# A change to a kernel

A Trainium2 kernel in raw Bass. Each change is traced through the code before it is run; then its result is given, and at the end why.

## The kernel

This version passes the check below. Parts that the changes do not touch are left out, as marked.

~~~python
from contextlib import ExitStack
import concourse.bass as bass
from concourse import mybir
F32 = mybir.dt.float32
F32R = mybir.dt.float32r
F16 = mybir.dt.float16
BF16 = mybir.dt.bfloat16
ALU = mybir.AluOpType
ACT = mybir.ActivationFunctionType
AX_X = mybir.AxisListType.X
P = 128
EPS = 1e-6
QUANT_EPS = 1e-5
ROUND = 12582912.0
def build(nc, x, cond, w, out):
    B, S, D = x.shape
    C = cond.shape[1]
    F = w["gate_w"].shape[0]
    H = 16
    DH = D // H
    SCALE = (H / D) ** 0.5
    KD = D // P
    KF = F // P
    TT = S // P
# ... lines 25 to 30 left out
    NCH = 2 * KF
    HALF = S // 2
    STEPS = 2 * H
# ... lines 34 to 36 left out
    GROUP = 4
# ... lines 38 to 41 left out
    T_OP = (T_OT + 3, T_OT + 4)
    T_SQ2, T_XN2, T_XT2, T_H2, T_HH2, T_HL2 = [T_OT + n for n in (6, 7, 8, 9, 10, 10)]
# ... lines 44 to 50 stand in the diff
    NG = H // GROUP
    KINDS = ("attn_gamma_w", "attn_beta_w", "ffn_gamma_w", "ffn_beta_w", "norm_w", "attn_alpha_w", "ffn_alpha_w")
    NSC = 5
    with ExitStack() as ctx:
        def sb(name, shape, dt=F32):
            return ctx.enter_context(nc.sbuf_tensor(name, shape, dt))
# ... lines 57 to 64 left out
        x2_d = nc.dram_tensor("x2_d", (B, S, D), F32).ap()
        wqkv = [sb(f"wqkv{i}", [P, KD, 3 * D], F32R) for i in range(2)]
# ... lines 67 to 73 stand in the diff
        half_pow = sb("half_pow", [P, TT], F32)
        condr = sb("condr", [B, C])
        condT = sb("condT", [C, B])
        p32 = sb("p32", [P, NP_BUF, 2 * S])
# ... lines 78 to 82 left out
        cur = sb("cur", [P, 2, NSC * KD])
        wabs = sb("wabs", [P, 1])
        wmean = sb("wmean", [P, 1])
        winv = sb("winv", [P, 1])
        wdeq = sb("wdeq", [P, 1])
        xa = sb("xa", [P, TT, D])
        xr = sb("xr", [P, TT, D])
        x1 = sb("x1", [P, TT, D])
        al = sb("al", [P, 3 * D])
        arow = al[0:B, :]
        obrow = xr[0:B, 0, :]
# ... lines 94 to 103 stand in the diff
        negmax = sb("negmax", [P, H, TT])
# ... lines 105 to 110 left out
        th = sb("th", [P, 2, HALF])
        ug = sb("ug", [P, 2, HALF])
        xt = [t[:, :, :].rearrange("p n t -> p (n t)") for t in (th, ug)]
        xn_flat = xn[:, :, :].rearrange("p t d -> p (t d)")
# ... lines 115 to 148 stand in the diff
        xa_load xr_load al_load sq1 ms1 rs1 xn1 xt1 h32_1 hh1 hl1
        qk_mm qk_h qk_r qk_m qk_l v_mm v_h parts0_st parts1_st v_st stack0_ld stack1_ld v0_ld v1_ld
# ... lines 151 to 159 left out
        def need(eng, name, per, b, k):
            v = b * per + k
            if isinstance(v, int) and (v <= 0 or b >= B):
                return
            eng.wait_ge(s[name], v)
# ... lines 165 to 169 left out
        def run_pipeline(eng, iteration):
            for i in range(-1, B + 1):
                iteration(i, i >= 1, 0 <= i < B, i + 1 < B)
        def timeline(i, prev, here, prep):
            there = (prep, here, prev)
            def at(z, t):
                return [i + 1 - t // STEPS] if t % STEPS == z and there[t // STEPS] else []
            def stream(z, t0):
                third = next(n for n in range(3) if t0 <= z + n * STEPS < t0 + STEPS)
                return [(i + 1 - third, z + third * STEPS - t0)] if there[third] else []
# ... lines 180 to 190 stand in the diff
                     [t[:, :, :].rearrange("p k n -> p (k n)")[:, 512 * g:512 * g + 512] for t in dst])
                    for g in range(len(tiles) // 4)]
        def cols(raw):
            return lambda r, k: raw[:, r, k * P:(k + 1) * P]
        WG = (groups(cols(raw_qkvo), 3 * KD, KD, wqkv)
# ... lines 196 to 202 stand in the diff
        @block.sync
        def _(sp):
            def need_sp(name, per, b, k):
                need(sp, name, per, b, k)
                past(sp, b)
            sp.dma_start(condr[:, :], cond).then_inc(s["cond_load"], 16)
# ... lines 209 to 222 left out
                need_sp("st_mm", 2 * STEPS, b - 1, HT * 4 * (tile + 1))
# ... lines 224 to 229 left out
                need_sp("pv_mm", NG * KT, b - 1, NG * KT // 2 * (tile + 1))
# ... lines 231 to 241 left out
            def store_parts(b, j):
                need_sp("qk_l", 2 * KD, b, j + 1)
                sp.dma_start(parts_d[bass.ds(b, 1), j % 2, :, (j // 2) * P:(j // 2 + 1) * P, :].rearrange("o n p t -> p (o n) t"),
                             qk3[:, j % 2, :, :]).then_inc(s[f"parts{j % 2}_st"], 16)
            def store_x2(b):
                need_sp("x2_", 2, b, 2)
# ... lines 248 to 257 stand in the diff
                    sp.dma_start(xa[:, :, :], rows_of(x, nxt)).then_inc(s["xa_load"], 16)
                if not isinstance(i, int) or i >= 2:
                    store_x2(i - 2)
                if prev:
                    need_sp("x1_", 2, last, 0)
                    sp.dma_start(xr[:, :, :], rows_of(x, last)).then_inc(s["xr_load"], 16)
# ... lines 264 to 274 left out
                if prep:
# ... lines 276 to 282 left out
                    sp.dma_start(v_d[bass.ds(nxt, 1), :, :, :, :].rearrange("o p t h w -> p (o t h w)"), v3[:, :, :, :]).then_inc(s["v_st"], 16)
                    v_load(nxt, 0)
                if here:
                    shift(i, 3)
# ... lines 287 to 311 stand in the diff
        def _(pool):
            pool.memset(ident[:, :], 0.0).then_inc(s["ident_set"], 1)
            pool.memset(ident_bf[:, :], 0.0).then_inc(s["ident_set"], 1)
# ... lines 315 to 340 left out
            def a_low(b, n):
                need(pool, "ah", NCH, b, n + 1)
                need(pool, "y_mm", NCH, b, n - 1)
                pool.tensor_tensor(a2[1][:, n % 2, :], a32[:, n % 2, :], a2[0][:, n % 2, :].bitcast(F32), ALU.subtract).then_inc(s["a_lo"], 1)
            def iteration(i, *there):
                at, stream = timeline(i, *there)
                for z in range(STEPS):
                    for b in at(z, T_SQ1):
                        rstd(b, 1)
                    for b in at(z, T_SQ2):
# ... lines 351 to 357 stand in the diff
                        h_lo(b, 2, hs)
# ... lines 359 to 361 left out
                    if isinstance(i, int) and i == -1 and z == T_V[1] + 3:
                        pool.wait_ge(s["wt_lo"], len(WG))
                        pool.wait_ge(s["qk_l"], 2 * KD)
                        pool.memset(kst[KROWS:KROWS + NPART, :, :], 1.0).then_inc(s["kones"], 1)
# ... lines 366 to 397 stand in the diff
                for g, (_, dst) in enumerate(gs):
                    act.wait_ge(s[t_sem], g + 1)
                    act.copy(dst[0], wbank[g % 4][:, :]).then_inc(s[hi_sem], 1)
# ... lines 401 to 414 left out
            def o_out(b, g):
                need(act, "pv_mm", NG * KT, b, KT * (g + 1))
                need(act, "o_tr", NG, b, g)
                act.copy(oraw[:, :], pvb[:, :]).then_inc(s["o_raw"], 1)
            def tanh(b, n):
                need(act, "gh_mm", NCH, b, n + 1)
# ... lines 421 to 427 stand in the diff
                act.copy(a2[0][:, n % 2, :], a32[:, n % 2, :]).then_inc(s["ah"], 1)
            def qk_high(b, j):
                need(act, "qk_mm", 2 * KD, b, j + 1)
                need(act, f"parts{j % 2}_st", 16 * KD, b, 16 * (j // 2))
                act.copy(qk3[:, j % 2, 0, :], gen[QK_BANK[j]][:, :]).then_inc(s["qk_h"], 1)
            def v_high(b, j):
                need(act, "v_mm", TT // 2, b, j + 1)
                need(act, "v_st", 16, b, 0)
                act.copy(v3[:, 2 * j:2 * j + 2, :, 0:DH], gen[V_BANK[j]][:, :].rearrange("p (t h d) -> p t h d", t=2, h=H)).then_inc(s["v_h"], 1)
            def qk_middle(b, j):
                need(act, "qk_r", 2 * KD, b, j + 1)
                act.copy(qk3[:, j % 2, 1, :], rest[j]).then_inc(s["qk_m"], 1)
            def o_high(b):
# ... lines 441 to 447 stand in the diff
                    for b, m in stream(z, T_PV + 1):
# ... lines 449 to 453 left out
                    for j, t in enumerate(T_V):
                        for b in at(z, t + 1):
# ... lines 456 to 462 stand in the diff
                        for b in at(z, t + 2):
# ... lines 464 to 478 left out
                    for b in at(z, T_HH2):
# ... lines 480 to 506 stand in the diff
            dve.tensor_copy(condT[:, :], gen[0][0:C, 0:B]).then_inc(s["cond_tc"], 1)
            dve.wait_ge(s["cw_t"], 1)
            n_cwT = len(KINDS) * D
            dve.tensor_copy(p32_flat[0:C, n_cw:n_cw + n_cwT], core_flat[0:C, 0:n_cwT]).then_inc(s["cw_tc"], 1)
# ... lines 511 to 519 left out
            def split_lo(gs, hi_sem, lo_sem):
                for g, (_, dst) in enumerate(gs):
                    dve.wait_ge(s[hi_sem], g + 1)
                    dve.tensor_tensor(dst[1], wbank[g % 4][:, :], dst[0].bitcast(F32), ALU.subtract).then_inc(s[lo_sem], 1)
# ... lines 524 to 529 left out
            def affine(b, i, gamma, beta, c):
                for k in range(KD):
                    need(dve, f"xt{i}", KD, b, k + 1)
                    scale = cur[:, c, gamma * KD + k:gamma * KD + k + 1]
# ... lines 534 to 540 left out
            def scaled(name, to, src, col):
                dve.tensor_tensor(tiles(to), tiles(src[:, :]),
                                  al[:, col:col + D].unsqueeze(1).broadcast_to([P, 2, D]), ALU.mult).then_inc(s[name], 1)
# ... lines 544 to 557 left out
            def heads_out(b, g):
# ... lines 559 to 565 left out
                dve.tensor_tensor(o[:, :, g * GROUP * DH:(g + 1) * GROUP * DH].rearrange("p q (h d) -> p q h d", d=DH), pv[:, :, :, 0:DH],
                                  orec[:, :, :].unsqueeze(3).broadcast_to([P, TT, GROUP, DH]), ALU.mult).then_inc(s["o_norm"], 1)
            def qk_rest(b, j):
                need(dve, "qk_h", 2 * KD, b, j + 1)
                dve.tensor_tensor(rest[j], gen[QK_BANK[j]][:, :], qk3[:, j % 2, 0, :], ALU.subtract).then_inc(s["qk_r"], 1)
# ... lines 571 to 577 stand in the diff
                    need(dve, "xr_load", 16, b, 16)
# ... lines 579 to 595 stand in the diff
                need(dve, "y_mm", NCH, b, KF * (c + 1))
# ... lines 597 to 617 stand in the diff
                    for c in range(2):
                        for b in at(z, T_DOWN[KF * (c + 1) - 1] + 1):
                            second_residual(b, c)
                    for b, m in stream(z, T_PV + 2):
                        if m % (2 * KT) == 2 * KT - 1:
                            heads_out(b, m // (2 * KT))
# ... lines 624 to 636 stand in the diff
                        dve.tensor_copy(cur[:, 0, :].unsqueeze(2), table[:, :, bass.ds(b, 1)]).then_inc(s["cur_set"], 1)
# ... lines 638 to 652 left out
                        o_low(b)
# ... lines 654 to 678 stand in the diff
                dve.tensor_reduce(q[0], hb[t % 2], AX_X, ALU.max, apply_absolute_value=True).then_inc(s["amax"], 1)
                need(dve, "amax", TT, b, t + 1)
                dve.tensor_scalar(q[1], q[0], QUANT_EPS, 1.0 / 127.0, ALU.max, ALU.mult).then_inc(s["qscale"], 1)
                need(dve, "qscale", 3 * TT, b, 3 * t + 1)
                dve.reciprocal(q[2], q[1]).then_inc(s["qscale"], 1)
                dve.tensor_scalar(q[3], q[1], wmean[:, 0:1], None, ALU.mult).then_inc(s["qscale"], 1)
                need(dve, "qscale", 3 * TT, b, 3 * t + 3)
                need(dve, "qi_", TT, b, t - 1)
                dve.tensor_scalar(q32[t % 2], hb[t % 2], q[2], ROUND, ALU.mult, ALU.add).then_inc(s["q32_"], 1)
            def q_copy(b, t):
                need(dve, "q_t", TT, b, t + 1)
                need(dve, "d_mm", TT, b, t - 1)
                dve.tensor_scalar(qT[t % 2], qt_bank, 127.0, -128.0, ALU.min, ALU.max).then_inc(s["q_tc"], 1)
            def finish(b, t):
# ... lines 693 to 718 stand in the diff
                passes = [(l[a], r[c]) for l, r in terms for a, c in ((0, 0), (0, 1), (1, 0))]
                for i, (l, r) in enumerate(passes):
                    last = pe.matmul(out_, l, r, start=start and i == 0, stop=stop and i == len(passes) - 1, **kw)
                return last
# ... lines 723 to 739 left out
            def transpose_weights(gs, t_sem, lo_sem):
                for g, (src, _) in enumerate(gs):
                    if gs is WG and g == 4 * KD * KD // 4:
                        pe.wait_ge(s["raw_ffn_load"], 16 * 3)
                    if g >= 4:
                        pe.wait_ge(s[lo_sem], g - 3)
                    for i, a in enumerate(src):
                        last = pe.transpose(wbank[g % 4][:, i * P:(i + 1) * P], a, ident[:, :])
                    last.then_inc(s[t_sem], 1)
# ... lines 749 to 758 left out
            def col(pair, k, a, n):
                return [t[:, k, a:a + n] for t in pair]
# ... lines 761 to 770 left out
            def scores(b, m):
                g, kt, pair = m // (2 * KT), m % (2 * KT) // 2, m % 2
# ... lines 773 to 810 left out
            def turn_o(b):
                need(pe, "o_norm", NG, b, NG)
                need(pe, "a_", NCH, b, 0)
# ... lines 814 to 820 stand in the diff
                    need(pe, "ol", KD, b, KD)
                if c == 1:
# ... lines 823 to 829 stand in the diff
                c, j = n // KF, n % KF
# ... lines 831 to 839 stand in the diff
                c, j = n // KF, n % KF
# ... lines 841 to 846 left out
                for t in range(2):
                    last = exact(gen[Y_BANK][:, t * D:(t + 1) * D],
# ... lines 849 to 868 stand in the diff
                    if not turned:
# ... lines 870 to 909 left out
                            swiglu_down(b, n)
# ... lines 911 to 935 stand in the diff
                    last = pe.transpose(qt_bank[:, j * P:(j + 1) * P], qi[t % 2][:, j * P:(j + 1) * P], ident_bf[:, :])
                last.then_inc(s["q_t"], 1)
# ... lines 938 to 960 stand in the diff
_INS = ["x", "cond_256"] + ["L0_cond_" + n for n in _L0] + ["L1_cond_" + n for n in _L1]
# ... lines 962 to 976 left out
~~~

## The check

Each version is built for the chip and then run in the instruction-level simulator with its race detector on. The run must end, and the outputs must be finite and agree with the reference within bounds. A version can fail by a data race, a semaphore race, a deadlock, NaN or inf, wrong values, a read of memory that it has not written, or a refusal by the build. The simulator fills memory that was never written with NaN and refuses most reads of bytes that still belong to an earlier tile.

## Change 1, to the kernel above

~~~diff
--- before.py
+++ after.py
@@ -44,7 +44,10 @@
     T_GH = [T_OT + 13 + n - (n > 5) for n in range(NCH)]
     T_DOWN = [t + 2 for t in T_GH]
     T_BIAS = T_OT + 17
-    Z_TERN = 4
+    Z_TERN = 10
+    Z_UP = 29
+    Z_TILES = 30
+    T_SLOTS = 2
     assert T_DOWN[-1] + 1 < 3 * STEPS
     KT = S // P
     NP_BUF = 6
@@ -67,7 +70,7 @@
         wo = [sb(f"wo{i}", [P, KD, D], F32R) for i in range(2)]
         wgh = [sb(f"wgh{i}", [P, KD, 2 * F], F32R) for i in range(2)]
         wout = [sb(f"wout{i}", [P, KF, D], F32R) for i in range(2)]
-        wup = wgh
+        wdown = sb("wdown", [P, KF, D], BF16)
         ident = sb("ident", [P, P], F32)
         ident_bf = sb("ident_bf", [P, P], BF16)
         ones = sb("ones", [P, P], F32)
@@ -94,10 +97,12 @@
         xn = sb("xn", [P, TT, D])
         stat = sb("stat", [P, 2, 3, TT])
         h32 = sb("h32", [P, KD, S])
+        hp_at = nc.sbuf_base
         hp = [sb(f"hp{i}", [P, KD, S], F32R) for i in range(2)]
         hs = [sb(f"hs{i}", [P, KD, S], F32R) for i in range(2)]
         qk3 = sb("qk3", [P, 2, NPART, S], BF16)
         v3 = sb("v3", [P, TT, H, VW])
+        stack_at = nc.sbuf_base
         qst = sb("qst", [P, H, S], BF16)
         kst = sb("kst", [P, H, S], BF16)
         vst = sb("vst", [P, TT, H, VW])
@@ -115,34 +120,46 @@
         rest = xt + [xn_flat[:, 0:S], xn_flat[:, S:2 * S]]
         a32 = sb("a32", [P, 2, HALF])
         a2 = [sb(f"a2{i}", [P, 2, HALF], F32R) for i in range(2)]
-        wdown = vst[:, :, :, :].rearrange("p t h w -> p (t h w)").bitcast(BF16)[:, 0:KF * D].rearrange("p (k n) -> p k n", n=D)
-        ge = p32
-        hb = [qst[:, 4 * i:4 * i + 4, :].bitcast(F32).rearrange("p a b -> p (a b)") for i in range(2)]
-        q32 = [qst[:, 8 + 4 * i:12 + 4 * i, :].bitcast(F32).rearrange("p a b -> p (a b)") for i in range(2)]
-        qi = [kst[:, 2 * i:2 * i + 2, :].rearrange("p a b -> p (a b)") for i in range(2)]
-        qT = [kst[:, 4 + 2 * i:6 + 2 * i, :].rearrange("p a b -> p (a b)") for i in range(2)]
+        wup = [nc.alloc_sbuf_tensor_at(f"wup{n}", [P, KD, 2 * F], F32R, offset=stack_at + n * H * S * 2) for n in range(2)]
+        raw_hp = nc.alloc_sbuf_tensor_at("raw_hp", [P, 2 * KD * S], F32, offset=hp_at)
+        v3_flat = v3[:, :, :, :].rearrange("p t h w -> p (t h w)")
+        vst_all = vst[:, :, :, :].rearrange("p t h w -> p (t h w)")
+        raw_up = [v3_flat.rearrange("p (n i) -> p n i", i=D), raw_hp[:, :].rearrange("p (n i) -> p n i", i=D)]
+        raw_down = v3_flat[:, 0:KD * F]
+        tern = raw_hp[:, 0:KD * F // 2].bitcast(BF16)
+        tiles_p32 = [p32[:, n, :] for n in range(NP_BUF)]
+        ge = tiles_p32[0].rearrange("p (c t) -> p c t", c=2)
+        hb, q32 = tiles_p32[1:3], tiles_p32[3:5]
+        xn_b = tiles_p32[5].rearrange("p (t d) -> p t d", d=D)
+        xr_b = vst_all[:, 0:TT * D].rearrange("p (t d) -> p t d", d=D)
+        x1_b = vst_all[:, TT * D:2 * TT * D].rearrange("p (t d) -> p t d", d=D)
+        h32_b = qk3[:, :, :, :].rearrange("p a n t -> p (a n t)")[:, 0:2 * KD * S].bitcast(F32).rearrange("p (k t) -> p k t", k=KD)
+        qi = [v3_flat.bitcast(BF16)[:, F * n:F * (n + 1)] for n in range(2)]
+        qT = [v3_flat.bitcast(BF16)[:, F * (2 + n):F * (3 + n)] for n in range(2)]
         qs = sb("qs", [P, TT, 4])
         stage_q = qst[:, :, :].rearrange("p h t -> p (h t)").bitcast(F32)
         stage_k = kst[:, :, :].rearrange("p h t -> p (h t)").bitcast(F32)
         raw_qkvo = stage_q[:, 0:4 * KD * D].rearrange("p (n i) -> p n i", i=D)
         raw_out = stage_q[:, 4 * KD * D:4 * KD * D + KD * F].rearrange("p (n i) -> p n i", i=F)
         raw_gh = stage_k.rearrange("p (n i) -> p n i", i=D)
-        raw_up = stage_q.rearrange("p (n i) -> p n i", i=D)
-        raw_down = stage_k[:, 0:KD * F]
-        tern_t = stage_k[:, KD * F:2 * KD * F]
-        tern = tern_t.bitcast(BF16)[:, 0:KD * F]
         core = ps("core", [P, 4, 512])
         smb = [core[:, n, :] for n in range(2)]
         stb = [core[:, 2 + n, :] for n in range(2)]
         core_flat = core[:, :, :].rearrange("p a b -> p (a b)")
         pvb = ps("pvb", [P, 512])
         gen = [ps(f"gen{i}", [P, 512]) for i in range(3)]
-        xt_bank = gen[0][:, 0:KD * P]
-        down_bank = gen[1][:, 0:D]
+        xt_bank = gen[1][:, 0:KD * P]
+        down_bank = gen[1][:, D:2 * D]
         qt_bank = pvb[:, :].bitcast(BF16)
         XT_BANK, QK_BANK, V_BANK, OT_BANK, OP_BANK = (2, 0), (0, 1, 1, 2), (0, 2), (0, 1), (1, 2)
         Y_BANK = 2
         wbank = gen + [pvb]
+        up_bank = smb + stb
+        tern_bank = gen[1][:, :].bitcast(BF16)
+        def two_banks(b, pair):
+            return (0, 2) if b == B - 1 else pair
+        def gh_bank(b, n):
+            return gen[0] if b == B - 1 else gen[n % 2]
         names = """past raw_ffn_load raw_up_load raw_down_load raw_qkvo_load cond_load ob_load ident_set consts_set cond_t cond_tc cw_t cw_tc
         tab_mm tab_copy row_mm row_copy row_ob alpha_stored kones
         wt_t wt_hi wt_lo cur_set cur2_set
@@ -180,11 +197,21 @@
             return at, stream
         L_SQ3, L_XN3, L_XT3, L_H3, L_HH3 = -3, -2, -2, -1, -1
         L_Q, L_QT, L_DOWN = 0, 1, 2
-        def tiles_at(i, prev, here, nxt):
-            def at(z, lag):
-                n = (z - lag) // TT
-                return [(i + n, (z - lag) % TT)] if (here, nxt, prev)[n] else []
+        FIRST_TILE = L_SQ3
+        N_BETWEEN = STEPS - Z_TILES + STEPS
+        def tile_at(step):
+            def at(lag):
+                n = step - lag
+                return [(n // TT, n % TT)] if 0 <= n < B * TT else []
             return at
+        def run_between(i, z, first_half, second_half):
+            n = z - Z_TILES if i == B - 1 else z + STEPS - Z_TILES if i == B else -1
+            if n >= 0:
+                (first_half, second_half)[n % T_SLOTS](tile_at(FIRST_TILE + n // T_SLOTS))
+        def run_after(first_half, second_half):
+            for step in range(FIRST_TILE + N_BETWEEN // T_SLOTS, B * TT + L_DOWN):
+                first_half(tile_at(step))
+                second_half(tile_at(step))
         def groups(raw, rows, kchunks, dst):
             tiles = [(r, k) for k in range(kchunks) for r in range(rows)]
             return [([raw(r, k) for r, k in tiles[4 * g:4 * g + 4]],
@@ -196,7 +223,7 @@
               + groups(cols(raw_qkvo[:, 3 * KD:4 * KD, :]), KD, KD, wo)
               + groups(cols(raw_gh), 2 * KF, KD, wgh)
               + groups(cols(raw_out), KD, KF, wout))
-        WG_UP = groups(cols(raw_up), 2 * KF, KD, wup)
+        WG_UP = groups(lambda r, k: raw_up[r // KF][:, r % KF, k * P:(k + 1) * P], 2 * KF, KD, wup)
         block = ctx.enter_context(nc.Block())
         def rows_of(t, b):
             return t[bass.ds(b, 1), :, :].rearrange("o (t p) d -> p (o t) d", p=P)
@@ -248,10 +275,9 @@
                 sp.dma_start(rows_of(x2_d, b), x1[:, :, :]).then_inc(s["x2_st"], 16)
             def iteration(i, prev, here, prep):
                 last, nxt = i - 1, i + 1
-                if not here and prev:
-                    sp.wait_ge(s["st_mm"], 2 * STEPS * B)
+                if i == B - 1:
+                    sp.wait_ge(s["v_st"], 16 * B)
                     sp.dma_start(raw_down.rearrange("p (r i) -> p r i", i=F), w["down_w"].rearrange("(r p) i -> p r i", p=P)).then_inc(s["raw_down_load"], 16)
-                    sp.dma_start(raw_up, w["up_w"].rearrange("(r p) i -> p r i", p=P)).then_inc(s["raw_up_load"], 16)
                 if prep:
                     need_sp("sq1", TT, nxt, 0)
                     need_sp("xn1", TT, nxt, 0)
@@ -287,25 +313,34 @@
                 if prep:
                     shift(nxt, 0)
                     stack(nxt, 1)
+                if i == B - 1:
+                    sp.wait_ge(s["tern_t_"], 2)
+                    for n in range(2):
+                        sp.dma_start(raw_up[n], w["up_w"][n * F:(n + 1) * F, :].rearrange("(r p) i -> p r i", p=P)).then_inc(s["raw_up_load"], 16)
+                for z in range(STEPS):
+                    run_between(i, z, first_half, second_half)
                 if prev and not here:
                     store_x2(last)
-            run_pipeline(sp, iteration)
-            sp.wait_ge(s["x2_st"], 16 * B)
             def tile_of(t, b, n):
                 return t[bass.ds(b, 1), n * P:(n + 1) * P, :].rearrange("o p d -> p (o d)")
-            def iteration_b(i, *there):
-                at = tiles_at(i, *there)
-                for z in range(TT):
-                    for b, t in at(z, L_SQ3):
-                        need_sp("xn3", TT, b, t + 1 - TT)
-                        sp.dma_start(xa[:, t, :], tile_of(x2_d, b, t)).then_inc(s[f"x2_ld{t}"], 16)
-                    for b, t in at(z, L_DOWN):
-                        need_sp("final", TT, b, t + 1)
-                        sp.dma_start(tile_of(out, b, t), x1[:, t, :]).then_inc(s[f"out_st{t}"], 16)
-                    for b, t in at(z, 0):
-                        need_sp("final", TT, b, t + 1 - TT)
-                        sp.dma_start(xr[:, t, :], tile_of(x2_d, b, t)).then_inc(s[f"xr_ld{t}"], 16)
-            run_pipeline(sp, iteration_b)
+            def first_half(at):
+                for b, t in at(L_SQ3):
+                    if t == 0:
+                        sp.wait_ge(s["x2_st"], 16 * (b + 1))
+                        sp.wait_ge(s["xn1"], TT * B)
+                    need_sp("xn3", TT, b, t + 1 - TT)
+                    sp.dma_start(xa[:, t, :], tile_of(x2_d, b, t)).then_inc(s[f"x2_ld{t}"], 16)
+                for b, t in at(L_DOWN):
+                    need_sp("final", TT, b, t + 1)
+                    sp.dma_start(tile_of(out, b, t), x1_b[:, t, :]).then_inc(s[f"out_st{t}"], 16)
+            def second_half(at):
+                for b, t in at(0):
+                    if b == 0 and t == 0:
+                        sp.wait_ge(s["pv_mm"], NG * KT * B)
+                    need_sp("final", TT, b, t + 1 - TT)
+                    sp.dma_start(xr_b[:, t, :], tile_of(x2_d, b, t)).then_inc(s[f"xr_ld{t}"], 16)
+            run_pipeline(sp, iteration)
+            run_after(first_half, second_half)
             for t in range(TT):
                 sp.wait_ge(s[f"out_st{t}"], 16 * B)
         @block.gpsimd
@@ -351,7 +386,8 @@
                         rstd(b, 2)
                     for n, t in enumerate(T_GH):
                         for b in at(z, t + 1):
-                            a_low(b, n)
+                            if b != B - 1:
+                                a_low(b, n)
                     for b in at(z, T_HL1):
                         h_lo(b, 1, hp)
                     for b in at(z, T_HL2):
@@ -366,32 +402,38 @@
                         pool.wait_ge(s["kones"], 1)
                     for b in at(z, T_BIAS):
                         bias(b)
-            run_pipeline(pool, iteration)
+                    for n, t in enumerate(T_GH):
+                        for b in at(z, t):
+                            if b == B - 1:
+                                a_low(b, n)
+                    run_between(i, z, first_half, second_half)
             def rstd_b(b, t):
                 need(pool, "sq3", TT, b, t + 1)
                 past(pool, b)
-                pool.tensor_scalar(stat[:, 0, 1, t:t + 1], stat[:, 0, 0, t:t + 1], 1.0 / D, EPS, ALU.mult, ALU.add).then_inc(s["ms3"], 1)
+                pool.tensor_scalar(stat[:, 1, 1, t:t + 1], stat[:, 1, 0, t:t + 1], 1.0 / D, EPS, ALU.mult, ALU.add).then_inc(s["ms3"], 1)
                 need(pool, "ms3", TT, b, t + 1)
-                pool.tensor_tensor(stat[:, 0, 2, t:t + 1], stat[:, 0, 1, t:t + 1], half_pow[:, 0:1], ALU.pow).then_inc(s["rs3"], 1)
+                pool.tensor_tensor(stat[:, 1, 2, t:t + 1], stat[:, 1, 1, t:t + 1], half_pow[:, 0:1], ALU.pow).then_inc(s["rs3"], 1)
             def h_lo_b(b, t):
                 need(pool, "hh3", TT, b, t + 1)
                 a = slice(t * P, (t + 1) * P)
-                pool.tensor_tensor(hs[1][:, :, a], h32[:, :, a], hs[0][:, :, a].bitcast(F32), ALU.subtract).then_inc(s["hl3"], 1)
+                pool.tensor_tensor(hp[1][:, :, a], h32_b[:, :, a], hp[0][:, :, a].bitcast(F32), ALU.subtract).then_inc(s["hl3"], 1)
             def integers(b, t):
+                if b == 0 and t == 0:
+                    pool.wait_ge(s["up_t"], len(WG_UP))
                 need(pool, "q32_", TT, b, t + 1)
                 need(pool, "q_t", TT, b, t - 1)
                 past(pool, b)
                 pool.tensor_scalar(qi[t % 2], q32[t % 2], -ROUND, 1.0, ALU.add, ALU.mult).then_inc(s["qi_"], 1)
-            def iteration_b(i, *there):
-                at = tiles_at(i, *there)
-                for z in range(TT):
-                    for b, t in at(z, L_SQ3):
-                        rstd_b(b, t)
-                    for b, t in at(z, L_HH3):
-                        h_lo_b(b, t)
-                    for b, t in at(z, L_Q):
-                        integers(b, t)
-            run_pipeline(pool, iteration_b)
+            def first_half(at):
+                for b, t in at(L_SQ3):
+                    rstd_b(b, t)
+                for b, t in at(L_HH3):
+                    h_lo_b(b, t)
+            def second_half(at):
+                for b, t in at(L_Q):
+                    integers(b, t)
+            run_pipeline(pool, iteration)
+            run_after(first_half, second_half)
         @block.scalar
         def _(act):
             def split_hi(gs, t_sem, hi_sem, lo_sem):
@@ -421,7 +463,7 @@
                 if n == 0:
                     need(act, "qk_l", 2 * KD, b + 2, 2)
                 need(act, "u_", NCH, b, n - 1)
-                act.activation(th[:, n % 2, :], gen[n % 2][:, 0:HALF], ACT.Tanh, scale=0.5).then_inc(s["tanh_"], 1)
+                act.activation(th[:, n % 2, :], gh_bank(b, n)[:, 0:HALF], ACT.Tanh, scale=0.5).then_inc(s["tanh_"], 1)
             def a_high(b, n):
                 need(act, "a_", NCH, b, n + 1)
                 need(act, "y_mm", NCH, b, n - 1)
@@ -441,7 +483,7 @@
                 need(act, "gh_mm", NCH, b, 0)
                 for k in range(KD):
                     need(act, "o_t", KD, b, k + 1)
-                    act.copy(hs[0][:, k, :], gen[OT_BANK[k]][:, :]).then_inc(s["oh"], 1)
+                    act.copy(hs[0][:, k, :], gen[two_banks(b, OT_BANK)[k]][:, :]).then_inc(s["oh"], 1)
             def iteration(i, *there):
                 at, stream = timeline(i, *there)
                 for z in range(STEPS):
@@ -456,7 +498,8 @@
                             v_high(b, j)
                     for n, t in enumerate(T_GH):
                         for b in at(z, t + 1):
-                            tanh(b, n)
+                            if b != B - 1:
+                                tanh(b, n)
                     for b, m in stream(z, T_ST):
                         exp(b, m)
                     for j, t in enumerate(T_QK):
@@ -480,27 +523,46 @@
                         h_hi(b, 2, hs)
                     for n, t in enumerate(T_GH):
                         for b in at(z, t + 1):
-                            a_high(b, n)
+                            if b != B - 1:
+                                a_high(b, n)
+                    for n, t in enumerate(T_GH):
+                        for b in at(z, t):
+                            if b == B - 1:
+                                tanh(b, n)
+                                a_high(b, n)
+                    for n in range(len(WG_UP) // 2):
+                        if i * STEPS + z == (B - 1) * STEPS + Z_UP + n:
+                            split_up(n)
+                    run_between(i, z, first_half, second_half)
+            def split_up(n):
+                for g in (2 * n, 2 * n + 1):
+                    act.wait_ge(s["up_t"], g + 1)
+                    act.copy(WG_UP[g][1][0], up_bank[g % 4]).then_inc(s["up_hi"], 1)
+            def first_half(at):
+                for b, t in at(L_HH3):
+                    if b == 0 and t == 0:
+                        act.wait_ge(s["up_t"], len(WG_UP))
+                    need(act, "h32_3", KD * TT, b, KD * (t + 1))
+                    need(act, "v2_mm", 2 * TT, b, 2 * (t + 1 - TT))
+                    a = slice(t * P, (t + 1) * P)
+                    act.copy(hp[0][:, :, a], h32_b[:, :, a]).then_inc(s["hh3"], 1)
+                for b, t in at(L_SQ3):
+                    if b == 0 and t == 0:
+                        act.wait_ge(s["pv_mm"], NG * KT * B)
+                    need(act, f"x2_ld{t}", 16, b, 16)
+                    need(act, "xt3", TT, b, t + 1 - TT)
+                    act.activation(xn_b[:, t, :], xa[:, t, :], ACT.Square, accum_out=stat[:, 1, 0, t:t + 1]).then_inc(s["sq3"], 1)
+                for b, t in at(0):
+                    gelu(b, t, 0)
+            def second_half(at):
+                for b, t in at(0):
+                    gelu(b, t, 1)
+            def gelu(b, t, c):
+                need(act, "g_mm", 2 * TT, b, 2 * t + c + 1)
+                need(act, "hmul", 2 * TT, b, 2 * t + c - 1)
+                act.activation(ge[:, c, :], smb[c], ACT.Gelu).then_inc(s["gelu"], 1)
             run_pipeline(act, iteration)
-            split_hi(WG_UP, "up_t", "up_hi", "up_lo")
-            def iteration_b(i, *there):
-                at = tiles_at(i, *there)
-                for z in range(TT):
-                    for b, t in at(z, L_HH3):
-                        need(act, "h32_3", KD * TT, b, KD * (t + 1))
-                        need(act, "v2_mm", 2 * TT, b, 2 * (t + 1 - TT))
-                        a = slice(t * P, (t + 1) * P)
-                        act.copy(hs[0][:, :, a], h32[:, :, a]).then_inc(s["hh3"], 1)
-                    for b, t in at(z, L_SQ3):
-                        need(act, f"x2_ld{t}", 16, b, 16)
-                        need(act, "xt3", TT, b, t + 1 - TT)
-                        act.activation(xn[:, t, :], xa[:, t, :], ACT.Square, accum_out=stat[:, 0, 0, t:t + 1]).then_inc(s["sq3"], 1)
-                    for b, t in at(z, 0):
-                        for c in range(2):
-                            need(act, "g_mm", 2 * TT, b, 2 * t + c + 1)
-                            need(act, "hmul", 2 * TT, b, 2 * t + c - 1)
-                            act.activation(ge[:, c, 0:S], smb[c], ACT.Gelu).then_inc(s["gelu"], 1)
-            run_pipeline(act, iteration_b)
+            run_after(first_half, second_half)
         @block.vector
         def _(dve):
             dve.wait_ge(s["cond_t"], 1)
@@ -571,7 +633,7 @@
             def o_low(b):
                 for k in range(KD):
                     need(dve, "oh", KD, b, k + 1)
-                    dve.tensor_tensor(hs[1][:, k, :], gen[OT_BANK[k]][:, :], hs[0][:, k, :].bitcast(F32), ALU.subtract).then_inc(s["ol"], 1)
+                    dve.tensor_tensor(hs[1][:, k, :], gen[two_banks(b, OT_BANK)[k]][:, :], hs[0][:, k, :].bitcast(F32), ALU.subtract).then_inc(s["ol"], 1)
             def first_residual(b, c):
                 if c == 0:
                     need(dve, "al_load", 16, b, 16)
@@ -579,17 +641,17 @@
                     need(dve, "x2_st", 16, b, 0)
                     need(dve, "qk_l", 2 * KD, b + 1, 2 * KD)
                 need(dve, "oproj", 2, b, c + 1)
-                scaled("xt_", xt[c], gen[OP_BANK[c]], 0)
+                scaled("xt_", xt[c], gen[two_banks(b, OP_BANK)[c]], 0)
                 need(dve, "xt_", 2, b, c + 1)
                 dve.tensor_tensor(x1[:, 2 * c:2 * c + 2, :], tiles(xt[c]), xr[:, 2 * c:2 * c + 2, :], ALU.add).then_inc(s["x1_"], 1)
             def swiglu(b, n):
                 need(dve, "tanh_", NCH, b, n + 1)
                 dve.scalar_tensor_tensor(out=ug[:, n % 2, :], in0=th[:, n % 2, :], scalar=1.0,
-                                         in1=gen[n % 2][:, 0:HALF], op0=ALU.add, op1=ALU.mult).then_inc(s["u_"], 1)
+                                         in1=gh_bank(b, n)[:, 0:HALF], op0=ALU.add, op1=ALU.mult).then_inc(s["u_"], 1)
                 need(dve, "u_", NCH, b, n + 1)
                 need(dve, "a_lo", NCH, b, n - 1)
                 dve.scalar_tensor_tensor(out=a32[:, n % 2, :], in0=ug[:, n % 2, :], scalar=0.5,
-                                         in1=gen[n % 2][:, HALF:2 * HALF], op0=ALU.mult, op1=ALU.mult).then_inc(s["a_"], 1)
+                                         in1=gh_bank(b, n)[:, HALF:2 * HALF], op0=ALU.mult, op1=ALU.mult).then_inc(s["a_"], 1)
             def second_residual(b, c):
                 if c == 0:
                     need(dve, "x1b", 1, b, 1)
@@ -597,21 +659,29 @@
                 scaled("yt", h32[:, c, :], gen[Y_BANK], D)
                 need(dve, "yt", 2, b, c + 1)
                 dve.tensor_tensor(x1[:, 2 * c:2 * c + 2, :], tiles(h32[:, c, :]), x1[:, 2 * c:2 * c + 2, :], ALU.add).then_inc(s["x2_"], 1)
-            def ternary_weights():
-                dve.wait_ge(s["raw_down_load"], 16)
-                dve.tensor_reduce(wabs[:, :], raw_down, AX_X, ALU.add, apply_absolute_value=True).then_inc(s["wsum"], 1)
-                dve.wait_ge(s["wsum_mm"], 1)
-                dve.tensor_scalar(wmean[:, :], pvb[:, 0:1], 1.0 / (D * F), QUANT_EPS, ALU.mult, ALU.max).then_inc(s["wq_"], 1)
-                dve.wait_ge(s["wq_"], 1)
-                dve.reciprocal(winv[:, :], wmean[:, :]).then_inc(s["wq_"], 1)
-                dve.wait_ge(s["wq_"], 2)
-                dve.tensor_scalar(tern_t, raw_down, winv[:, 0:1], 1.0, ALU.mult, ALU.min).then_inc(s["wq_"], 1)
-                dve.wait_ge(s["wq_"], 3)
-                dve.tensor_scalar(raw_down, tern_t, -1.0, ROUND, ALU.max, ALU.add).then_inc(s["wq_"], 1)
-                dve.wait_ge(s["wq_"], 4)
-                dve.tensor_scalar(tern, raw_down, ROUND, None, ALU.subtract).then_inc(s["tern"], 1)
-                dve.wait_ge(s["tern_t_"], 1)
-                dve.tensor_copy(wdown[:, :, :].rearrange("p k n -> p (k n)"), core_flat[:, 0:KD * P * KF // 2].bitcast(BF16)).then_inc(s["tern_c"], 1)
+            def ternary_weights(step):
+                if step == 0:
+                    dve.wait_ge(s["raw_down_load"], 16)
+                    dve.tensor_reduce(wabs[:, :], raw_down, AX_X, ALU.add, apply_absolute_value=True).then_inc(s["wsum"], 1)
+                if step == 1:
+                    dve.wait_ge(s["wsum_mm"], 1)
+                    dve.tensor_scalar(wmean[:, :], gen[1][:, 0:1], 1.0 / (D * F), QUANT_EPS, ALU.mult, ALU.max).then_inc(s["wq_"], 1)
+                    dve.wait_ge(s["wq_"], 1)
+                    dve.reciprocal(winv[:, :], wmean[:, :]).then_inc(s["wq_"], 1)
+                    dve.wait_ge(s["wq_"], 2)
+                    dve.tensor_scalar(raw_down, raw_down, winv[:, 0:1], 1.0, ALU.mult, ALU.min).then_inc(s["wq_"], 1)
+                    dve.wait_ge(s["wq_"], 3)
+                    dve.tensor_scalar(raw_down, raw_down, -1.0, ROUND, ALU.max, ALU.add).then_inc(s["wq_"], 1)
+                    dve.wait_ge(s["wq_"], 4)
+                    dve.tensor_scalar(tern, raw_down, ROUND, None, ALU.subtract).then_inc(s["tern"], 1)
+                if step >= 2:
+                    n = step - 2
+                    dve.wait_ge(s["tern_t_"], n + 1)
+                    dve.tensor_copy(wdown[:, n * KF // 2:(n + 1) * KF // 2, :].rearrange("p k n -> p (k n)"), tern_bank).then_inc(s["tern_c"], 1)
+            def split_up(n):
+                for g in (2 * n, 2 * n + 1):
+                    dve.wait_ge(s["up_hi"], g + 1)
+                    dve.tensor_tensor(WG_UP[g][1][1], up_bank[g % 4], WG_UP[g][1][0].bitcast(F32), ALU.subtract).then_inc(s["up_lo"], 1)
             def iteration(i, *there):
                 at, stream = timeline(i, *there)
                 for z in range(STEPS):
@@ -624,13 +694,12 @@
                     for g, t in enumerate(T_TURN):
                         for b in at(z, t):
                             shift_parts(b, g)
-                    if isinstance(i, int) and i == B and z == Z_TERN:
-                        ternary_weights()
                     for b, m in stream(z, T_MAX):
                         maxima(b, 2 * m)
                     for n, t in enumerate(T_GH):
                         for b in at(z, t + 1):
-                            swiglu(b, n)
+                            if b != B - 1:
+                                swiglu(b, n)
                     for b, m in stream(z, T_MAX):
                         maxima(b, 2 * m + 1)
                     for b in at(z, T_XN1):
@@ -654,25 +723,36 @@
                     for j, t in enumerate(T_QK):
                         for b in at(z, t + 1):
                             qk_rest(b, j)
-            run_pipeline(dve, iteration)
-            split_lo(WG_UP, "up_hi", "up_lo")
+                    if i == B - 1 and 0 <= z - Z_TERN < 4:
+                        ternary_weights(z - Z_TERN)
+                    for n, t in enumerate(T_GH):
+                        for b in at(z, t):
+                            if b == B - 1:
+                                swiglu(b, n)
+                    for n in range(len(WG_UP) // 2):
+                        if i * STEPS + z == (B - 1) * STEPS + Z_UP + n:
+                            split_up(n)
+                    run_between(i, z, first_half, second_half)
             def norm_b(b, t):
                 if t == 0:
                     need(dve, "h32_3", KD * TT, b, 0)
                     dve.tensor_copy(cur[:, 0, :].unsqueeze(2), table[:, :, bass.ds(b, 1)]).then_inc(s["cur_set"], 1)
                 need(dve, "rs3", TT, b, t + 1)
-                dve.tensor_scalar(xn[:, t, :], xa[:, t, :], stat[:, 0, 2, t:t + 1], None, ALU.mult).then_inc(s["xn3"], 1)
+                dve.tensor_scalar(xn_b[:, t, :], xa[:, t, :], stat[:, 1, 2, t:t + 1], None, ALU.mult).then_inc(s["xn3"], 1)
             def scale_b(b, t):
+                if b == 0 and t == 0:
+                    for n in range(2):
+                        dve.wait_ge(s[f"parts{n}_st"], 16 * KD * B)
                 need(dve, "xt3", TT, b, t + 1)
                 if t == 0:
                     need(dve, "cur_set", 1, b, B + 1)
                 for k in range(KD):
-                    dve.tensor_scalar(h32[:, k, t * P:(t + 1) * P], xt_bank[:, k * P:(k + 1) * P], cur[:, 0, 4 * KD + k:4 * KD + k + 1],
+                    dve.tensor_scalar(h32_b[:, k, t * P:(t + 1) * P], xt_bank[:, k * P:(k + 1) * P], cur[:, 0, 4 * KD + k:4 * KD + k + 1],
                                       None, ALU.mult).then_inc(s["h32_3"], 1)
             def h_mul(b, t, c):
                 need(dve, "gelu", 2 * TT, b, 2 * t + c + 1)
                 need(dve, "v2_mm", 2 * TT, b, 2 * t + c + 1)
-                dve.tensor_tensor(hb[t % 2][:, c * S:(c + 1) * S], stb[c], ge[:, c, 0:S], ALU.mult).then_inc(s["hmul"], 1)
+                dve.tensor_tensor(hb[t % 2][:, c * S:(c + 1) * S], stb[c], ge[:, c, :], ALU.mult).then_inc(s["hmul"], 1)
             def quantise(b, t):
                 need(dve, "hmul", 2 * TT, b, 2 * t + 2)
                 q = [qs[:, t, n:n + 1] for n in range(4)]
@@ -693,26 +773,26 @@
                 need(dve, "d_mm", TT, b, t + 1)
                 need(dve, f"xr_ld{t}", 16, b, 16)
                 need(dve, f"out_st{t}", 16, b, 0)
-                dve.scalar_tensor_tensor(out=x1[:, t, :], in0=down_bank, scalar=qs[:, t, 3:4],
-                                         in1=xr[:, t, :], op0=ALU.mult, op1=ALU.add).then_inc(s["final"], 1)
-            def iteration_b(i, *there):
-                at = tiles_at(i, *there)
-                for z in range(TT):
-                    for b, t in at(z, L_H3):
-                        scale_b(b, t)
-                    for b, t in at(z, L_XN3):
-                        norm_b(b, t)
-                    for b, t in at(z, 0):
-                        h_mul(b, t, 0)
-                    for b, t in at(z, L_DOWN):
-                        finish(b, t)
-                    for b, t in at(z, 0):
-                        h_mul(b, t, 1)
-                    for b, t in at(z, L_QT):
-                        q_copy(b, t)
-                    for b, t in at(z, 0):
-                        quantise(b, t)
-            run_pipeline(dve, iteration_b)
+                dve.scalar_tensor_tensor(out=x1_b[:, t, :], in0=down_bank, scalar=qs[:, t, 3:4],
+                                         in1=xr_b[:, t, :], op0=ALU.mult, op1=ALU.add).then_inc(s["final"], 1)
+            def first_half(at):
+                for b, t in at(L_H3):
+                    scale_b(b, t)
+                for b, t in at(L_XN3):
+                    norm_b(b, t)
+                for b, t in at(0):
+                    h_mul(b, t, 0)
+                for b, t in at(L_DOWN):
+                    finish(b, t)
+            def second_half(at):
+                for b, t in at(0):
+                    h_mul(b, t, 1)
+                for b, t in at(L_QT):
+                    q_copy(b, t)
+                for b, t in at(0):
+                    quantise(b, t)
+            run_pipeline(dve, iteration)
+            run_after(first_half, second_half)
         @block.tensor
         def _(pe):
             def exact(out_, terms, start=True, stop=True, **kw):
@@ -814,7 +894,7 @@
                 need(pe, "v_h", TT // 2, b + 1, TT // 2)
                 for k in range(KD):
                     for t in range(TT):
-                        last = pe.transpose(gen[OT_BANK[k]][:, t * P:(t + 1) * P], o[:, t, k * P:(k + 1) * P], ident[:, :])
+                        last = pe.transpose(gen[two_banks(b, OT_BANK)[k]][:, t * P:(t + 1) * P], o[:, t, k * P:(k + 1) * P], ident[:, :])
                     last.then_inc(s["o_t"], 1)
             def project_o(b, c):
                 if c == 0:
@@ -823,7 +903,7 @@
                     need(pe, "yt", 2, b, 0)
                     need(pe, "h32_1", KD, b + 2, 1)
                 for t in range(2):
-                    last = exact(gen[OP_BANK[c]][:, t * D:(t + 1) * D],
+                    last = exact(gen[two_banks(b, OP_BANK)[c]][:, t * D:(t + 1) * D],
                                  [(col(oT, k, (2 * c + t) * P, P), col(wo, k, 0, D)) for k in range(KD)])
                 last.then_inc(s["oproj"], 1)
             def gate_hidden(b, n):
@@ -831,9 +911,9 @@
                 if n == 0:
                     need(pe, "hl2", KD, b, KD)
                     need(pe, "v_h", TT // 2, b + 2, 1)
-                need(pe, "a_", NCH, b, n - 1)
+                need(pe, "a_", NCH, b, n if b == B - 1 else n - 1)
                 for k2 in range(2):
-                    last = exact(gen[n % 2][:, k2 * HALF:(k2 + 1) * HALF],
+                    last = exact(gh_bank(b, n)[:, k2 * HALF:(k2 + 1) * HALF],
                                  [(col(wgh, k, k2 * F + j * P, P), col(hs, k, c * HALF, HALF)) for k in range(KD)])
                 last.then_inc(s["gh_mm"], 1)
             def swiglu_down(b, n):
@@ -849,20 +929,34 @@
                                  [([p[:, n % 2, t * P:(t + 1) * P] for p in a2], [p[:, j, :] for p in wout])],
                                  start=(j == 0 and t == 0), stop=(j == KF - 1), skip_group_check=True)
                 last.then_inc(s["y_mm"], 1)
-            def ternary_weights():
-                pe.wait_ge(s["wsum"], 1)
-                pe.matmul(pvb[:, 0:1], ones[:, :], wabs[:, :], start=True, stop=True).then_inc(s["wsum_mm"], 1)
-                pe.wait_ge(s["tern"], 1)
-                down_t = core_flat[:, 0:KD * P * KF // 2].bitcast(BF16)
-                for j in range(KF):
-                    for r in range(KD):
-                        last = pe.transpose(down_t[:, (j * KD + r) * P:(j * KD + r + 1) * P], tern[:, r * F + j * P:r * F + (j + 1) * P], ident_bf[:, :])
-                last.then_inc(s["tern_t_"], 1)
+            def ternary_weights(step):
+                if step == 0:
+                    pe.wait_ge(s["xt_"], 2 * (B - 1))
+                    pe.wait_ge(s["wsum"], 1)
+                    pe.matmul(gen[1][:, 0:1], ones[:, :], wabs[:, :], start=True, stop=True).then_inc(s["wsum_mm"], 1)
+                if step >= 2:
+                    n = step - 2
+                    pe.wait_ge(s["tern"], 1)
+                    if n == 1:
+                        pe.wait_ge(s["tern_c"], 1)
+                    for j in range(KF // 2):
+                        for r in range(KD):
+                            a = r * F + (n * KF // 2 + j) * P
+                            last = pe.transpose(tern_bank[:, (j * KD + r) * P:(j * KD + r + 1) * P], tern[:, a:a + P], ident_bf[:, :])
+                    last.then_inc(s["tern_t_"], 1)
+            def turn_up(n):
+                if n == 0:
+                    pe.wait_ge(s["raw_up_load"], 16 * 2)
+                    pe.wait_ge(s["exp_"], 2 * STEPS * B)
+                for g in (2 * n, 2 * n + 1):
+                    if g >= 4:
+                        pe.wait_ge(s["up_lo"], g - 3)
+                    for c, a in enumerate(WG_UP[g][0]):
+                        last = pe.transpose(up_bank[g % 4][:, c * P:(c + 1) * P], a, ident[:, :])
+                    last.then_inc(s["up_t"], 1)
             def iteration(i, *there):
                 at, stream = timeline(i, *there)
                 for z in range(STEPS):
-                    if isinstance(i, int) and i == B and z == Z_TERN:
-                        ternary_weights()
                     turned = [(b, g) for g, t in enumerate(T_TURN) for b in at(z, t)]
                     for b, g in turned:
                         shift_turn(b, g)
@@ -911,25 +1005,30 @@
                     for b, m in stream(z, T_PV + 1):
                         if m % (2 * KT) == 2 * KT - 1:
                             turn_group(b, m // (2 * KT))
-            run_pipeline(pe, iteration)
-            pe.wait_ge(s["x2_"], 2 * B)
-            pe.wait_ge(s["raw_up_load"], 16)
-            transpose_weights(WG_UP, "up_t", "up_lo")
-            pe.wait_ge(s["up_lo"], len(WG_UP))
-            pe.wait_ge(s["tern_c"], 1)
+                    if i == B - 1 and 0 <= z - Z_TERN < 4:
+                        ternary_weights(z - Z_TERN)
+                    for n in range(len(WG_UP) // 2):
+                        if i * STEPS + z == (B - 1) * STEPS + Z_UP + n:
+                            turn_up(n)
+                    run_between(i, z, first_half, second_half)
             def norm_t_b(b, t):
                 need(pe, "xn3", TT, b, t + 1)
                 need(pe, "h32_3", KD * TT, b, KD * t)
+                need(pe, "final", TT, b, t - L_DOWN + L_XT3 + 1)
                 for k in range(KD):
-                    last = pe.transpose(xt_bank[:, k * P:(k + 1) * P], xn[:, t, k * P:(k + 1) * P], ident[:, :])
+                    last = pe.transpose(xt_bank[:, k * P:(k + 1) * P], xn_b[:, t, k * P:(k + 1) * P], ident[:, :])
                 last.then_inc(s["xt3"], 1)
             def unit(b, t, c):
                 if c == 0:
+                    if b == 0 and t == 0:
+                        pe.wait_ge(s["up_lo"], len(WG_UP))
                     need(pe, "hl3", TT, b, t + 1)
                 for bank, first, sem_, free in ((smb[c], F, "g_mm", "gelu"), (stb[c], 0, "v2_mm", "hmul")):
                     need(pe, free, 2 * TT, b, 2 * t + c - 1)
-                    exact(bank, [(col(hs, k, t * P, P), col(wup, k, first + c * S, S)) for k in range(KD)]).then_inc(s[sem_], 1)
+                    exact(bank, [(col(hp, k, t * P, P), col(wup, k, first + c * S, S)) for k in range(KD)]).then_inc(s[sem_], 1)
             def q_transpose(b, t):
+                if b == 0 and t == 0:
+                    pe.wait_ge(s["o_norm"], NG * B)
                 need(pe, "qi_", TT, b, t + 1)
                 need(pe, "q_tc", TT, b, t)
                 for j in range(KF):
@@ -938,23 +1037,24 @@
             def down(b, t):
                 need(pe, "q_tc", TT, b, t + 1)
                 need(pe, "final", TT, b, t)
+                pe.wait_ge(s["h32_3"], KD * min(b * TT + t + L_DOWN - L_H3 + 1, B * TT))
                 for j in range(KF):
                     last = pe.matmul(down_bank, qT[t % 2][:, j * P:(j + 1) * P], wdown[:, j, :], start=(j == 0), stop=(j == KF - 1))
                 last.then_inc(s["d_mm"], 1)
-            def iteration_b(i, *there):
-                at = tiles_at(i, *there)
-                for z in range(TT):
-                    for b, t in at(z, 0):
-                        unit(b, t, 0)
-                    for b, t in at(z, L_DOWN):
-                        down(b, t)
-                    for b, t in at(z, 0):
-                        unit(b, t, 1)
-                    for b, t in at(z, L_QT):
-                        q_transpose(b, t)
-                    for b, t in at(z, L_XT3):
-                        norm_t_b(b, t)
-            run_pipeline(pe, iteration_b)
+            def first_half(at):
+                for b, t in at(0):
+                    unit(b, t, 0)
+                for b, t in at(L_DOWN):
+                    down(b, t)
+            def second_half(at):
+                for b, t in at(0):
+                    unit(b, t, 1)
+                for b, t in at(L_QT):
+                    q_transpose(b, t)
+                for b, t in at(L_XT3):
+                    norm_t_b(b, t)
+            run_pipeline(pe, iteration)
+            run_after(first_half, second_half)
 _L0 = ("attn_gamma_w", "attn_beta_w", "W_q", "W_k", "W_v", "W_o", "attn_alpha_w", "ffn_gamma_w", "ffn_beta_w",
        "gate_w", "hidden_w", "out_w", "out_b", "ffn_alpha_w")
 _L1 = ("norm_w", "up_w", "down_w")
~~~

### Trace

1. Hunks in order.
- Constants: Z_TERN 4→10, new Z_UP=29, Z_TILES=30, T_SLOTS=2.
- `wup` no longer aliases `wgh`; `wdown` gets its own BF16 buffer.
- Overlays: `wup` over `qst`/`kst`, `raw_hp` (with `raw_up[1]` and `tern`) over `hp`, `raw_up[0]`/`raw_down`/`qi`/`qT` over `v3`, `xr_b`/`x1_b` over `vst`, `h32_b` over `qk3`, and `ge`/`hb`/`q32`/`xn_b` over `p32`.
- Banks: `xt_bank` and `down_bank` share gen[1]; the last batch uses gen[0]/gen[2].
- Second layer: `run_between`/`run_after` replace `iteration_b`.
- sp: raw_down, raw_up and tile loads move into iterations B-1 and B.
- pool, act, dve, pe: last-batch SwiGLU in its own slots; ternary, `split_up`, `turn_up` and tiles interleaved; `stat[:, 1]` and `hp` replace `stat[:, 0]` and `hs`.

2. Sizes. `first + c * S` for two c fills F, so F=2S. A 512-column bank fits S=512, F=1024, KF=8, KD=2, D=256, TT=4, STEPS=32. `raw_up` needs 8 rows of 256 in `v3`, so VW=32. `wup0` is 2·2048·4=16384 bytes, the size of `qst` (16·512·2); the offset step `H*S*2` is the same. `raw_hp` is 2048 floats, both `hp` buffers. `tern` is 2048 bf16. `h32_b` needs 2048 of the bf16 in `qk3`. `qi` plus `qT` take 4096 bf16, exactly `v3`. `xr_b` plus `x1_b` take 2048 floats, exactly `vst`. All fit. The SBUF total cannot be formed; printed growth is 4096 bytes of `wdown`.

3. `raw_down` into `v3`: SP waits `v_st` 16·B, so every v store has landed. `tern` into `hp`: are the v matmuls finished? DVE waits `raw_down_load`, which follows v_st, v_h and v_mm; the qk side follows from qk_l on DVE. Closed.

4. `raw_up` overwrites `raw_down` and `tern` after `tern_t_`≥2, which PE posts after the last transpose of `tern`; the last read of `raw_down` precedes `tern`. PE posts it at z=13 of B-1, with no need of SP's later commands. Closed.

5. Bank gen[1] under the ternary steps. `T_DOWN[-1]=T_OT+29` and the assert give T_OT≤65; the `(n > 5)` squeeze is needed only at 65, so 65 is likely. Batch B-2 then projects at z=4,5 of B-1 and gate 1 takes gen[1] at z=15. PE waits `xt_`≥2(B-1) first, and transposes 1 wait `tern_c`≥1. Does gate 1 wait for the second tern_c copy? Its line needs only earlier `a_`. DVE does the copy at z=13, before the maxima of z=14, which scores of the next step would wait for to reuse `smb`; that wait is left out.

6. `turn_up`: 8 groups, n=0..3 at z=29,30,31 and z=0 of B. It waits both raw_up loads and `exp_`≥64·B. Whether exp posts 64 per batch is in left-out lines. Scores precede exps, so `qst`, `kst` and `stb` are then free. Groups 4 and up wait `up_lo` g-3; DVE and ACT split in the same z. No cycle: turn_up(2) at z=31 needs split_up(0) of z=29.

7. Tiles start at step -3, z=30 of B-1. ACT waits `pv_mm` for all batches before writing `xn_b`. Could an exp that PV needs come later on ACT? `turn_up` already expects all exps by z=29, so ACT has issued them; PV timing is left out, but T_OT=65 with heads_out at T_PV+2 fits T_PV about 31, last PV at z=30.

8. SP in iteration B: `N_BETWEEN=34`, so 17 steps, tiles 0..16. `x2_st`≥16·(b+1) is asked for b up to 4, while `store_x2(B-1)` stands after the loop. With B≥6 this is no cycle; B=4 or 5 would hang. B is not printed. `store_x2(B-2)` is issued at the start of iteration B, so the first residual of B-1 gets its count.

9. gen[1] with `xt` and `down` halves. At step s, `down` takes tile s-2 and waits `h32_3` KD·(s+2), that is scale_b through tile s+1, done by DVE in the first half. `norm_t_b` takes tile s+2 and waits `final` s-1, that is finish through tile s-2. So PE never writes that bank while DVE reads it. The first norm_t_b waits `xn3`, behind the last B-2 swiglu on DVE. The end is clamped by `min(..., B * TT)`. Closed.

10. Last-batch SwiGLU: gates all use gen[0] and wait `a_`≥n. Gates 5 and 6 share a z: gate 6 waits swiglu 5, which needs tanh 5, before `a_high(5)` on ACT. `a_high(6)` needs `y_mm` 5, from down 4 one z later; gate 7 needs swiglu 6, which needs only tanh 6 and a_lo 5. No cycle.

11. `turn_o(B-1)` writes gen[2], the Y bank of B-2. Is `yt` of B-2 waited? The printed waits are `o_norm` and `a_`. DVE issues the second residual at z=31, ahead of heads_out in the z loop; with the last heads_out at z=31 or later, `o_norm` covers it. The Trainium skill's VectorE page calls the queue strict FIFO with a drain per op. `project_o` c=0 into gen[0] waits `ol` KD. Closes for T_PV≥30.

12. Overlays in tiles. `h32_b`: DVE waits both `parts` stores. `hp[0]`: ACT waits `up_t` 8; Pool follows `hh3`. `qi`: Pool waits `up_t`. `qT` follows `q_t`. `xr_b`: SP waits all PV. `x1_b` follows. `smb`/`stb`: unit waits `up_lo` 8. pvb: q_transpose waits `o_norm`. `x1` is untouched until stored.

13. `stat[:, 1]` is used while norm 2 of B-1 runs at z about 7 of B. If norm 2 uses index 1, this collides; `rstd` is left out. The move away from 0 fits norm 2 holding index 0, as the moves away from `hs` and `h32` avoid that norm's buffers.

14. GpSimd touches only SBUF in the new lines. GELU and Tanh on ScalarE read PSUM; one PSUM tensor per DVE instruction holds in `finish` and `h_mul`. Gate and tanh products with two reads of one bank are separate instructions.

15. Forecast: no printed line yields a certain fault. The riskiest new access is the shared gen[1] of `xt_bank` and `down_bank`, closed by the `h32_3` wait in `down` and the `final` wait in `norm_t_b`. Residual risk lies in gate 1 against the second `tern_c`, and in the stat index, both possible data races. A pass is the likelier result.

Verdict before the run: it passes the check (chance of passing: 68 in 100).

### Result

The version passed the check. It also gave the right result on a Trainium2 chip.

## Why change 1 passed

A near version failed with a data race:

~~~text
PsumBankConflict: PSUM bank conflict (core 0): DVE READ(gen1) and the earlier PE WRITE(gen1) both use PSUM bank 6, partitions 0-31, and nothing orders them: the earlier instruction is PE instruction #4695 and engine DVE is only synchronized with PE instructions through #4675.
Prior Instruction I-14900 :  PE Matmult out=[dt.float32@gen1_set+256:[[512, 128], [1, 256]]] in=[dt.bfloat16@wdown_set+1792:[[2048, 128], [1, 256]], dt.bfloat16@v3_set+2944:[[4096, 128], [1, 128]]] start_tensor_calc=False stop_tensor_calc=True tile_size=(128, 128) tile_position=(0, 0)  update:S[d_mm]++1
[cut]
~~~

From that version to this one:

~~~diff
--- before.py
+++ after.py
@@ -1015,4 +1015,5 @@
                 need(pe, "xn3", TT, b, t + 1)
                 need(pe, "h32_3", KD * TT, b, KD * t)
+                need(pe, "final", TT, b, t - L_DOWN + L_XT3 + 1)
                 for k in range(KD):
                     last = pe.transpose(xt_bank[:, k * P:(k + 1) * P], xn_b[:, t, k * P:(k + 1) * P], ident[:, :])
@@ -1037,4 +1038,5 @@
                 need(pe, "q_tc", TT, b, t + 1)
                 need(pe, "final", TT, b, t)
+                pe.wait_ge(s["h32_3"], KD * min(b * TT + t + L_DOWN - L_H3 + 1, B * TT))
                 for j in range(KF):
                     last = pe.matmul(down_bank, qT[t % 2][:, j * P:(j + 1) * P], wdown[:, j, :], start=(j == 0), stop=(j == KF - 1))
~~~

The version holds most narrowly in PSUM bank gen[1], where `xt_bank` (columns 0 to 255) and `down_bank` (columns 256 to 511) now lie together. The skill's PSUM rule, which the message applies, is that PE and VectorE must be ordered per bank and quadrant, even at disjoint columns.

The near version's PE write is named: `gen1_set+256` with `update:S[d_mm]++1` is the last matmul of `down`. DVE was synchronized only through #4675. From there through #4695 are 20 instructions, as many as the 12 matmuls of `unit(b, t, 0)` (two banks, KD=2, three passes) and the 8 of `down`. So #4675 is likely the last transpose of the previous step's `norm_t_b`, and the unnamed DVE read likely `scale_b`, whose only wait on PE is `xt3`.

The added wait in `down` closes this. L_H3 is -1, so at step s, for tile s-2, it asks for KD·(s+2) of `h32_3`: every read through tile s+1, the one made in the same half step. At the end `B * TT` clamps it.

The added `final` wait in `norm_t_b` closes the other direction. For tile s+2 it asks for s-1, so `finish` has read `down_bank` through tile s-2 before transposes write the bank. The version with only one of these lines was not run.

The trace in hindsight. Step 9 decided it, and its counts recompute. One false attribution: step 11, "VectorE page calls the queue strict FIFO". That page gives the drain; the strict FIFO queue is stated on the TensorE and PSUM pages. The firmer closer is `need(dve, "yt", 2, b, c + 1)`, which DVE passes in `second_residual` before the later `heads_out`.

Steps 5, 6, 7, 11 and 13 rested on left-out lines or on guesses (T_OT=65, T_PV about 31, the index in `rstd`). For this build the pass settles those doubts: no race at gate 1 after the second `tern_c`, none on `stat`. Step 8 names only B of 4 and 5, but by the same count every B below 6 would hang, so the pass implies B is at least 6; B is not printed. Step 8 also places all 17 steps in iteration B; the first of them, with the load of tile 0, falls at z=30 and 31 of B-1, as step 7 says.

To carry over. When a change puts two PSUM tiles in different columns of one bank, check for each PE write of one tile that a wait covers the other engine's last read of the other tile, in both directions and with the step lags counted.
